# A change to a kernel

A Trainium2 kernel in raw Bass. Each change is traced through the code before it is run; then its result is given, and at the end why.

## The inputs

From the reference program:

~~~python
kernel_name = 'mk_gnn_ffn_d1_gnn_r8_44c12b'
~~~

The reference program's inputs, by name, type and shape:

~~~text
x: float32 [6250, 256]
src: int32 [106250]
dst: int32 [106250]
edge_type_400: int32 [106250]
L0_gnn_rel1: float32 [400, 256]
L0_gnn_W_in1: float32 [256, 256]
L0_gnn_W_out1: float32 [256, 256]
L0_gnn_W_loop1: float32 [256, 256]
L0_gnn_b1: float32 [256]
L0_gnn_rel2: float32 [400, 256]
L0_gnn_W_in2: float32 [256, 256]
L0_gnn_W_out2: float32 [256, 256]
L0_gnn_W_loop2: float32 [256, 256]
L0_gnn_b2: float32 [256]
L0_gnn_res: float32 [1]
L0_gnn_mu_w: float32 [256, 256]
L0_gnn_mu_b: float32 [256]
L0_ffn_Wr: float32 [256, 8]
L0_ffn_br: float32 [8]
L0_ffn_W1: float32 [8, 256, 512]
L0_ffn_b1: float32 [8, 512]
L0_ffn_W2: float32 [8, 512, 256]
L0_ffn_b2: float32 [8, 256]
L0_ffn_gamma: float32 [256]
L0_ffn_beta: float32 [256]
~~~

## The kernel

This version passes the check below. Parts that the changes do not touch are left out, as marked.

~~~python
from contextlib import ExitStack
import concourse.bass as bass
from concourse import mybir
ALU = mybir.AluOpType
ACT = mybir.ActivationFunctionType
F32 = mybir.dt.float32
I32 = mybir.dt.int32
U32 = mybir.dt.uint32
F32R = mybir.dt.float32r
AX_X = mybir.AxisListType.X
ds = bass.ds
P = 128
NODES, DIM = 6250, 256
DC = DIM // P
# ... lines 15 to 20 stand in the diff
RING = 16
GROUPS_IN_RING = RING // GROUP
TILES_HALF = -(-HALF // (P * RING)) * RING
TILES = 2 * TILES_HALF
GROUPS = TILES // GROUP
STEPS = TILES // RING
WIN = 80
# ... lines 28 to 30 left out
WINDOWS = -(-NODES // WIN)
ACC_W = NODES_PAD
assert NODES - 1 + WIN <= ACC_W
# ... lines 34 to 41 left out
HID = 512
HC = HID // P
EXPERTS = 8
TOP = 2
EPS = 1e-5
DEEP = 4
BUFS = 4
CAPACITY = float(-(-NODES * 5 // (4 * EXPERTS)))
def wait_past(eng, sem, value):
    if not isinstance(value, int) or value > 0:
        eng.wait_ge(sem, value)
def wait_apart(eng, sem, value, passed):
    if not isinstance(value, int) or value > 0:
        eng.wait_ge(sem, value)
        eng.sem_inc(passed, 1)
def over_chunks(eng, *stages, ring=2, deep=None):
    unroll = deep or ring
    def turn(c, step, q):
        for lag, stage in stages:
            if not isinstance(c, int) or 0 <= c - lag < CHUNKS:
# ... lines 62 to 69 left out
    with eng.Fori(apart, CHUNKS // unroll) as i:
        for q in range(unroll):
            turn(unroll * i + q, i, q)
    for c in range(CHUNKS // unroll * unroll, CHUNKS + last):
        turn(c, c // unroll, c % unroll)
class Scope:
# ... lines 76 to 82 left out
    def sb(self, name, shape, dt=F32):
        return self.ctx.enter_context(self.nc.sbuf_tensor(f"{self.name}_{name}", shape, dt))
    def ps(self, name, shape, dt=F32):
        return self.ctx.enter_context(self.nc.psum_tensor(f"{self.name}_{name}", shape, dt))
# ... lines 87 to 94 stand in the diff
    return pe.matmul(out, a[0], b[0], start=False, stop=last)
def phase_setup(nc, K, x, dst_tiles, src_tiles, res, emb, emb_t, types):
    with ExitStack() as ctx:
# ... lines 98 to 101 left out
        real = s.sb("real", [P, TILES])
# ... lines 103 to 112 left out
        e_t = s.sb("e_t", [P, BUFS, DC, CHUNK])
        stats = s.sb("stats", [P, BUFS, 2, 6])
        mv = s.sb("mv", [P, BUFS, 2, 2])
        rstd = s.sb("rstd", [P, BUFS, 2])
        tr = [s.ps(f"tr{b}", [P, DC, CHUNK]) for b in range(BUFS)]
# ... lines 118 to 127 left out
        mv_done = s.sem("mv_done")
        rstd_done = s.sem("rstd_done")
# ... lines 130 to 132 left out
        stored = [s.sem(f"stored{b}") for b in range(BUFS)]
# ... lines 134 to 136 left out
        def _(sp):
            sp.dma_start(dst_i[:], dst_tiles).then_inc(dst_in, 16)
            sp.dma_start(types_i[0:TYPE_ROWS], types.rearrange("(p k) -> p k", p=TYPE_ROWS)).then_inc(types_in, 16)
            sp.dma_start(K["res"][:], res.partition_broadcast(P)).then_inc(res_in, 16)
            sp.dma_start(K["src"][:], src_tiles).then_inc(src_in, 16)
            def load(c, b, n):
                wait_past(sp, emb_done, c + 1 - BUFS)
                sp.dma_start(x_rows[:, b], rows_of(x, c)).then_inc(x_in[b], 16)
            def store(c, b, n):
                sp.wait_ge(emb_done, c + 1)
                sp.dma_start(rows_of(emb, c), e_rows[:, b]).then_inc(stored[b], 16)
                sp.wait_ge(copied, c + 1)
                sp.dma_start(emb_t[ds(c, 1)].rearrange("o p f -> p (o f)"),
                             e_t[:, b].rearrange("p k n -> p (k n)")).then_inc(stored[b], 16)
# ... lines 151 to 153 left out
            for b in range(BUFS):
                sp.wait_ge(stored[b], 32 * -(-(CHUNKS - b) // BUFS))
        @block.gpsimd
        def _(pool):
# ... lines 158 to 161 left out
            pool.memset(K["minus_half"][:], -0.5).then_inc(consts, 1)
            pool.memset(K["eps"][:], EPS).then_inc(consts, 1)
# ... lines 164 to 175 left out
            def inverse_deviation(c, b, n):
                pool.wait_ge(mv_done, 2 * c + 2)
                wait_past(pool, emb_done, c + 1 - BUFS)
                pool.tensor_tensor(rstd[:, b], mv[:, b, :, 1], K["eps"][:], ALU.add).then_inc(rstd_done, 1)
                pool.wait_ge(rstd_done, 2 * c + 1)
                pool.tensor_tensor(rstd[:, b], rstd[:, b], K["minus_half"][:, 0:2], ALU.pow).then_inc(rstd_done, 1)
            over_chunks(pool, (0, inverse_deviation), ring=BUFS)
        @block.vector
        def _(dve):
# ... lines 185 to 204 left out
            def normalize(c, b, n):
# ... lines 206 to 208 left out
                for j in range(2):
                    ins = dve.tensor_scalar(e_rows[:, b, j], x_rows[:, b, j], mv[:, b, j, 0:1],
# ... lines 211 to 245 left out
            def copy(c, b, n):
                act.wait_ge(tr_done, c + 1)
                wait_past(act, stored[b], 32 * n)
                act.copy(e_t[:, b], tr[b][:]).then_inc(copied, 1)
# ... lines 250 to 272 left out
def phase_edges(nc, K, layer, nodes, rel):
    first = layer == 0
    with ExitStack() as ctx:
# ... lines 276 to 447 left out
        def _(pe):
# ... lines 449 to 492 left out
            def long():
                def sum_window(q):
                    for k in range(DC):
                        for part in (m_hi, m_lo):
                            for t in range(GROUP):
                                ins = pe.matmul(sums_t[0][:, k, :], part[:, q % 2, t, k * P:(k + 1) * P],
                                                sel_at(q, t, WIN), start=(part is m_hi and t == 0),
                                                stop=(part is m_lo and t == GROUP - 1))
                    if first:
                        for t in range(GROUP):
                            ins = pe.matmul(sums_t[0][:, DC, :], K["ones_r"][:], sel_at(q, t, WIN),
# ... lines 504 to 519 left out
def phase_dense(nc, K, layer, prev_t, next_t, next_rows, W_in, W_out, W_loop, b, tail=None):
    first = layer == 0
    with ExitStack() as ctx:
# ... lines 523 to 526 left out
        h_t = work[:, 0].rearrange("p b (k n) -> p b k n", k=DC)
        rows = work[:, 1].rearrange("p b (j d) -> p b j d", j=2)
        w = [s.sb(f"w{k}", [P, n_mat, DC, DIM], F32R) for k in range(2)]
        b_sb = s.sb("b", [P, DC])
        prev = s.sb("prev", [P, DEEP, DC, CHUNK])
        prev_parts = [s.sb(f"prev{k}", [P, 2, DC, CHUNK], F32R) for k in range(2)]
        scaled = [s.sb(f"scaled{k}", [P, 2, 2, DC, CHUNK], F32R) for k in range(2)]
        lin = [s.ps(f"lin{k}", [P, DC, CHUNK]) for k in range(2)]
        tr = [s.ps(f"tr{k}", [P, 2, DIM]) for k in range(2)]
        own = lin if first else [s.ps(f"own{k}", [P, DC, CHUNK]) for k in range(2)]
# ... lines 537 to 546 left out
        h_done = s.sem("h_done")
        tr_done = s.sem("tr_done")
        rows_done = s.sem("rows_done")
        rows_out = [s.sem(f"rows_out{k}") for k in range(2)]
# ... lines 551 to 555 left out
        else:
            x, mu_w, mu_b, x2_dram, xl_dram, Wr, br = tail
            route_in = s.sem("route_in")
            mub_sb = s.sb("mu_b", [P, DIM])
            xb = s.sb("xb", [P, DEEP, 2, DIM])
            x2 = xb
            h_parts = [s.sb(f"h{k}", [P, 2, DC, CHUNK], F32R) for k in range(2)]
            h_hi = s.sem("h_hi")
            h_lo = s.sem("h_lo")
            stats = s.sb("stats", [P, 2, 2, 6])
            mv = s.sb("mv", [P, 2, 2, 2])
            rstd = s.sb("rstd", [P, 2, 2])
            mu = [s.ps(f"mu{k}", [P, 2, DIM]) for k in range(2)]
            var = s.sb("var", [P, 2, 2])
            var_done = s.sem("var_done")
            minus_mean = s.sb("minus_mean", [P, 2, 2])
            x_in = [s.sem(f"x_in{k}") for k in range(DEEP)]
            normed = s.sem("normed")
            combined = s.sem("combined")
            centred = s.sem("centred")
            xb_done = s.sem("xb_done")
            mu_done = s.sem("mu_done")
            x2_done = s.sem("x2_done")
            stats_done = s.sem("stats_done")
            mv_done = s.sem("mv_done")
            rstd_done = s.sem("rstd_done")
            cols = K["zeros"][:].rearrange("p n k -> p (n k)").rearrange("p (k n) -> p k n", k=DC)
            cols_done = s.sem("cols_done")
            cols_hi = s.sem("cols_hi")
            cols_lo = s.sem("cols_lo")
            x2_out = [s.sem(f"x2_out{k}") for k in range(DEEP)]
        passed = s.sem("passed")
        act_passed = s.sem("act_passed")
# ... lines 589 to 591 left out
        def degrees(c):
            return K["deg"][:, ds(c * CHUNK, CHUNK)]
        def part(k, c):
            return K["ln_parts"][:, k, ds(c, 1)].rearrange("p o k n -> p (o k) n")
        def copies(c):
            return DC * (c + 1) + (DC if isinstance(c, int) and (c + 1) * CHUNK > NODES else 0)
        block = ctx.enter_context(nc.Block())
        def low_part(eng, h, c, b):
            eng.wait_ge(scaled_hi, 2 * c + h + 1)
            wait_past(eng, lin_done, c - 1)
            eng.tensor_tensor(scaled[1][:, b, h], sums(h, c).rearrange("p n k -> p k n"),
                              scaled[0][:, b, h].bitcast(F32), ALU.subtract).then_inc(scaled_lo[h], 1)
        @block.sync
        def _(sp):
            matrices = (W_in, W_out, W_loop) if first else (W_in, W_out, W_loop, mu_w)
# ... lines 607 to 611 left out
            if not first:
                sp.dma_start(mub_sb[:], mu_b.partition_broadcast(P)).then_inc(w_in, 16)
                sp.dma_start(K["wr"][:], Wr.rearrange("(c p) e -> p c e", p=P)).then_inc(route_in, 16)
                sp.dma_start(K["br"][:], br.partition_broadcast(P)).then_inc(route_in, 16)
            def load(c, b, n, d, m):
                wait_past(sp, h_done, c + 1 - DEEP)
                sp.dma_start(prev[:, d].rearrange("p k n -> p (k n)"),
                             prev_t[ds(c, 1)].rearrange("o p f -> p (o f)")).then_inc(prev_in[d], 16)
            def load_x(c, b, n, d, m):
                wait_apart(sp, rows_done, c + 1 - DEEP, sp_passed)
                wait_past(sp, x2_out[d], 16 * m)
                sp.dma_start(xb[:, d], rows_of(x, c)).then_inc(x_in[d], 16)
            def store_t(c, b, n, d, m):
                sp.wait_ge(h_done, c + 1)
                sp.dma_start(next_t[ds(c, 1)].rearrange("o p f -> p (o f)"),
# ... lines 627 to 638 stand in the diff
                over_chunks(sp, (0, load), (2, load_x), (5, store_x2), deep=DEEP)
            if not first:
                sp.wait_ge(route_in, 32)
            for k in range(2):
                times = (CHUNKS + 1 - k) // 2
                sp.wait_ge(rows_out[k], 16 * times)
                if first:
                    sp.wait_ge(t_out[k], 16 * times)
            if not first:
                for d in range(DEEP):
                    sp.wait_ge(x2_out[d], 16 * -(-(CHUNKS - d) // DEEP))
        @block.gpsimd
        def _(pool):
            def previous_low(c, b, n, d, m):
                pool.wait_ge(prev_hi, c + 1)
                wait_past(pool, lin_done, c - 1)
                pool.tensor_tensor(prev_parts[1][:, b], prev[:, d], prev_parts[0][:, b].bitcast(F32),
                                   ALU.subtract).then_inc(prev_lo, 1)
            def scaled_low(c, b, n, d, m):
                low_part(pool, 1, c, b)
            if first:
                over_chunks(pool, (1, scaled_low), (1, previous_low), deep=DEEP)
                return
            pool.wait_ge(w_in, 16 * (n_mat + 2))
# ... lines 663 to 671 stand in the diff
                                   ALU.add).then_inc(xb_done, 1)
# ... lines 673 to 684 stand in the diff
        def _(dve):
            if first:
                dve.tensor_scalar(K["deg"][:], K["deg"][:], 1.0, None, ALU.max).then_inc(clamped, 1)
                dve.wait_ge(clamped, 1)
            def scale(c, b, n, d, m):
                if first:
                    dve.reciprocal(degrees(c), degrees(c)).then_inc(normed, 1)
                    dve.wait_ge(normed, c + 1)
                for h in range(2):
                    dve.tensor_tensor(sums(h, c), sums(h, c), degrees(c).unsqueeze(2).to_broadcast([P, CHUNK, DC]),
                                      ALU.mult).then_inc(scaled_done, 1)
            def scaled_low(c, b, n, d, m):
                low_part(dve, 0, c, b)
                if not first:
                    low_part(dve, 1, c, b)
# ... lines 700 to 727 stand in the diff
                    dve.tensor_tensor(w[1][:].rearrange("p a c m -> p (a c m)"), w_raw,
                                      w[0][:].rearrange("p a c m -> p (a c m)").bitcast(F32),
                                      ALU.subtract).then_inc(w_split, 1)
            if first:
# ... lines 732 to 736 left out
        def _(pe):
            pe.wait_ge(w_split, 2)
            def linear(c, b, n, d, m):
                pe.wait_ge(prev_lo, c + 1)
                for h in range(2):
                    pe.wait_ge(scaled_lo[h], c + 1)
                if first:
# ... lines 744 to 764 stand in the diff
                ins.then_inc(tr_done, 1)
# ... lines 766 to 772 stand in the diff
                ins.then_inc(mu_done, 1)
            def to_columns(c, b, n, d, m):
# ... lines 775 to 781 stand in the diff
            if first:
                over_chunks(pe, (0, linear), (1, to_rows), deep=DEEP)
# ... lines 784 to 786 left out
        def _(act):
            def first_high(c, *place):
                if isinstance(c, int) and c == 0:
                    if first:
                        scaled_high(c, *place)
                    act.wait_ge(w_in, 16 * (n_mat + (1 if first else 2)))
                    act.copy(w[0][:].rearrange("p a c m -> p (a c m)"), w_raw).then_inc(w_split, 1)
            def previous_high(c, b, n, d, m):
                act.wait_ge(prev_in[d], 16 * (m + 1))
                wait_past(act, lin_done, c - 1)
                act.copy(prev_parts[0][:, b], prev[:, d]).then_inc(prev_hi, 1)
            def scaled_high(c, b, n, d, m):
                if not first:
                    wait_past(act, lin_done, c - 1)
                for h in range(2):
                    if first:
                        wait_apart(act, scaled_done, 2 * c + h + 1, act_passed)
                    act.copy(scaled[0][:, b, h], sums(h, c).rearrange("p n k -> p k n")).then_inc(scaled_hi, 1)
            def later_high(c, *place):
                if not isinstance(c, int) or c > 0:
                    scaled_high(c, *place)
# ... lines 808 to 819 stand in the diff
            def clear(c, b, n, d, m):
                for h in range(2):
                    wait_apart(act, scaled_lo[h], c + 1, act_passed)
                    act.copy(K["acc"][:, ds(h * ACC_W + c * CHUNK, CHUNK), :], K["zeros"][:]).then_inc(cleared, 1)
            def tanh(c, b, n, d, m):
                if first:
                    act.wait_ge(lin_done, c + 1)
                    wait_past(act, tr_done, c - 1)
# ... lines 828 to 851 stand in the diff
            else:
                over_chunks(act, (2, tanh), (0, previous_high), (2, h_high), (0, scaled_high), (0, first_high),
                            (4, normalize), (6, copy_columns), deep=DEEP)
def phase_ffn(nc, K, x2_dram, xl_dram, W1, b1, W2, b2, gamma, beta, out):
    with ExitStack() as ctx:
        s = Scope(nc, ctx, "ffn")
        U = TOP * HC
        area = K["in_deg"][:]
        used = 0
        def carve(*shape, part):
# ... lines 862 to 865 left out
            at = part[:, used:used + size]
            used += size
            names = " ".join("abc"[:len(shape)])
            return at.rearrange(f"p ({names}) -> p {names}", **dict(zip("abc", shape[:-1])))
        w1 = [carve(TOP, DC, HID, part=area) for _ in range(2)]
        w2 = [carve(TOP, HC, DIM, part=area), s.sb("w2_lo", [P, TOP, HC, DIM], F32R)[:]]
        mean_b = s.sb("mean_b", [P, DC, P])[:]
        work = s.sb("work", [P, TOP * (HC * DIM + DC * HID)])[:]
        used = 0
        w2_raw = carve(TOP, HC, DIM, part=work)
        w1_raw = carve(TOP, DC, HID, part=work)
        used = 0
        y = carve(2, 2, DIM, part=work)
        o = carve(2, 2, DIM, part=work)
        full = carve(2, U // 2, CHUNK, part=work)
        hid = [s.sb(f"hid{k}", [P, 2, U, CHUNK], F32R) for k in range(2)]
        b2_sb = s.sb("b2", [P, TOP, DIM])
        affine = s.sb("affine", [P, 3, DIM])
        xl = s.sb("xl", [P, 2, 2, DIM])
        x2 = s.sb("x2", [P, 2, 2, DIM])
        b1_sb = s.sb("b1", [P, TOP, HC])
        mean = s.sb("mean", [P, DC])
        lg = s.sb("lg", [P, EXPERTS])
        ex = s.sb("ex", [P, EXPERTS])
        rw = s.sb("rw", [P, EXPERTS])
        cap = s.sb("cap", [P, EXPERTS])
        one = s.sb("one", [P, 8])
# ... lines 893 to 898 stand in the diff
        up = [s.ps(f"up{k}", [P, 512]) for k in range(4)]
        down = [s.ps(f"down{k}", [P, 2, DIM]) for k in range(2)]
        route = s.ps("route", [P, 512])
        small_in = s.sem("small_in")
        routed = s.sem("routed")
        mean_ready = s.sem("mean_ready")
# ... lines 905 to 910 stand in the diff
        w1_hi = s.sem("w1_hi")
        w1_lo = s.sem("w1_lo")
# ... lines 913 to 915 left out
        rows_in = [s.sem(f"rows_in{k}") for k in range(2)]
        biased = s.sem("biased")
        up_done = s.sem("up_done")
        gelu_done = s.sem("gelu_done")
        hid_hi = s.sem("hid_hi")
        hid_lo = s.sem("hid_lo")
        down_done = s.sem("down_done")
        y_done = s.sem("y_done")
        stats_done = s.sem("stats_done")
        mv_done = s.sem("mv_done")
        rstd_done = s.sem("rstd_done")
        z_done = s.sem("z_done")
        g_done = s.sem("g_done")
        o_done = s.sem("o_done")
        stored = [s.sem(f"stored{k}") for k in range(2)]
        passed = s.sem("passed")
        block = ctx.enter_context(nc.Block())
        @block.sync
        def _(sp):
            sp.dma_start(affine[:, 0], gamma.partition_broadcast(P)).then_inc(small_in, 16)
            sp.dma_start(affine[:, 1], beta.partition_broadcast(P)).then_inc(small_in, 16)
            sp.wait_ge(top_ready, 1)
            chosen = [sp.value_load(top_i[0:1, k:k + 1], min_val=0, max_val=EXPERTS - 1) for k in range(TOP)]
            for k, e in enumerate(chosen):
                sp.dma_start(w1_raw[:, k], W1[ds(e, 1)].rearrange("o (c p) f -> p (o c) f", p=P)).then_inc(w1_in[k], 16)
                sp.dma_start(b1_sb[:, k], b1[ds(e, 1)].rearrange("o (c p) -> p (o c)", p=P),
                             allow_slow_non_contiguous=True).then_inc(b1_in, 16)
            for k, e in enumerate(chosen):
                sp.dma_start(w2_raw[:, k], W2[ds(e, 1)].rearrange("o (c p) d -> p (o c) d", p=P)).then_inc(experts_in, 16)
# ... lines 945 to 955 stand in the diff
        @block.gpsimd
        def _(pool):
            pool.wait_ge(small_in, 32)
# ... lines 959 to 974 stand in the diff
            links = 0
            def link(ins):
                nonlocal links
                links += 1
# ... lines 979 to 988 stand in the diff
                dve.wait_ge(exp_done, turn)
                link(dve.tensor_reduce(one[:, 1:2], ex[:], AX_X, ALU.add))
                link(dve.reciprocal(one[:, 2:3], one[:, 1:2]))
                link(dve.tensor_scalar(rw[:], ex[:], one[:, 2:3], None, ALU.mult))
# ... lines 993 to 1000 stand in the diff
            dve.tensor_tensor(lg[:, 0:1], top[:, 1:2], top[:, 0:1], ALU.subtract).then_inc(shifted, 1)
            dve.wait_ge(exp_done, 3)
            link(dve.tensor_scalar(one[:, 3:4], ex[:, 0:1], 1.0, None, ALU.add))
# ... lines 1004 to 1011 stand in the diff
            dve.tensor_scalar(affine[:, 2], b2_sb[:, 0], w_top[:, 0:1], None, ALU.mult).then_inc(weighted, 1)
            dve.wait_ge(weighted, 3)
            dve.scalar_tensor_tensor(affine[:, 2], b2_sb[:, 1], w_top[:, 1:2], affine[:, 2], ALU.mult,
                                     ALU.add).then_inc(weighted, 1)
            def w2_low(c, *place):
                if isinstance(c, int) and c == 0:
                    dve.wait_ge(w2_split, 1)
                    dve.tensor_tensor(w2[1], w2_raw, w2[0].bitcast(F32), ALU.subtract).then_inc(w2_split, 1)
            def low(half):
# ... lines 1021 to 1050 stand in the diff
            pe.wait_ge(mean_ready, 1)
            for k in range(DC):
                ins = pe.matmul(route[:, 0:EXPERTS], mean_b[:, k], K["wr"][:, k], start=(k == 0), stop=(k == DC - 1))
# ... lines 1054 to 1066 stand in the diff
                pe.wait_ge(hid_lo, 2 * c + 2)
# ... lines 1068 to 1074 stand in the diff
                                      u == 0, u == U - 1)
                ins.then_inc(down_done, 1)
            over_chunks(pe, (0, widen), (1, narrow))
        @block.scalar
        def _(act):
            for turn in range(2):
                act.wait_ge(shifted, turn + 1)
# ... lines 1082 to 1090 stand in the diff
                    act.wait_ge(weighted, 2)
                    act.copy(w2[0], w2_raw).then_inc(w2_split, 1)
            def gelu(half):
                def stage(c, b, n):
                    wait_past(act, hid_lo, 2 * c + half - 1)
# ... lines 1096 to 1109 stand in the diff
    emb = nc.dram_tensor("emb", [NODES_PAD, DIM], F32, kind="Internal").ap()
    emb_t = nc.dram_tensor("emb_t", [CHUNKS, P, DC * CHUNK], F32, kind="Internal").ap()
    h = nc.dram_tensor("h", [NODES_PAD, DIM], F32, kind="Internal").ap()
    h_t = nc.dram_tensor("h_t", [CHUNKS, P, DC * CHUNK], F32, kind="Internal").ap()
    x2 = nc.dram_tensor("x2", [NODES_PAD, DIM], F32, kind="Internal").ap()
    xl = nc.dram_tensor("xl", [NODES_PAD, DIM], F32, kind="Internal").ap()
    with ExitStack() as ctx:
        K = {}
        def keep(name, shape, dt=F32):
            K[name] = ctx.enter_context(nc.sbuf_tensor(name, shape, dt))
        for name, shape, alias, alias_shape in (("acc", [P, 2 * ACC_W, DC], "ln_parts", [P, 2, CHUNKS, DC, CHUNK]),
                                                ("deg", [P, ACC_W], "in_deg", [P, ACC_W])):
            at = -(-nc.sbuf_base // 32) * 32
            keep(name, shape)
            K[alias] = nc.alloc_sbuf_tensor_at(alias, alias_shape, F32R, offset=at)
            assert nc.sbuf_base == at + 4 * shape[1] * (shape[2] if len(shape) == 3 else 1)
# ... lines 1126 to 1130 left out
        keep("minus_half", [P, 2])
        keep("eps", [P, 2])
        keep("zeros", [P, CHUNK, DC])
        keep("node_iota", [P, WIN])
        keep("res", [P, 1])
        keep("node_sums", [P, DC, CHUNKS])
# ... lines 1137 to 1178 left out
~~~

## The check

Each version is built for the chip and then run in the instruction-level simulator with its race detector on. The run must end, and the outputs must be finite and agree with the reference within bounds. A version can fail by a data race, a semaphore race, a deadlock, NaN or inf, wrong values, a read of memory that it has not written, or a refusal by the build. The simulator fills memory that was never written with NaN and refuses most reads of bytes that still belong to an earlier tile.

## Change 1, to the kernel above

~~~diff
--- before.py
+++ after.py
@@ -15,6 +15,7 @@
 CHUNK = 2 * P
 CHUNKS = -(-NODES // CHUNK)
 NODES_PAD = CHUNKS * CHUNK
+LAST_PARTS = -(-(NODES - (CHUNKS - 1) * CHUNK) // P)
 EDGES = 106250
 HALF = EDGES // 2
 GROUP = 4
@@ -87,8 +88,12 @@
     def sem(self, name):
         self.sems.append(self.nc.alloc_semaphore(f"{self.name}_{name}"))
         return self.sems[-1]
-def rows_of(dram, c):
-    return dram[ds(c * CHUNK, CHUNK), :].rearrange("(j p) d -> p j d", p=P)
+def parts(c):
+    return LAST_PARTS if isinstance(c, int) and c == CHUNKS - 1 else 2
+def width(c):
+    return P * parts(c)
+def rows_of(dram, c, n=2):
+    return dram[ds(c * CHUNK, n * P), :].rearrange("(j p) d -> p j d", p=P)
 def product(pe, out, a, b, first=True, last=True):
     pe.matmul(out, a[1], b[0], start=first, stop=False)
     pe.matmul(out, a[0], b[1], start=False, stop=False)
@@ -627,12 +632,12 @@
                              h_t[:, b].rearrange("p k n -> p (k n)")).then_inc(t_out[b], 16)
             def store_rows(c, b, n, d, m):
                 sp.wait_ge(rows_done, c + 1)
-                sp.dma_start(rows_of(next_rows, c), rows[:, b]).then_inc(rows_out[b], 16)
+                sp.dma_start(rows_of(next_rows, c, parts(c)), rows[:, b, 0:parts(c)]).then_inc(rows_out[b], 16)
             def store_x2(c, b, n, d, m):
                 sp.wait_ge(x2_done, c + 1)
-                sp.dma_start(rows_of(x2_dram, c), x2[:, d]).then_inc(x2_out[d], 16)
+                sp.dma_start(rows_of(x2_dram, c, parts(c)), x2[:, d, 0:parts(c)]).then_inc(x2_out[d], 16)
                 sp.wait_ge(rows_done, c + 1)
-                sp.dma_start(rows_of(xl_dram, c), rows[:, b]).then_inc(rows_out[b], 16)
+                sp.dma_start(rows_of(xl_dram, c, parts(c)), rows[:, b, 0:parts(c)]).then_inc(rows_out[b], 16)
             if first:
                 over_chunks(sp, (0, load), (3, store_t), (4, store_rows), deep=DEEP)
             else:
@@ -663,9 +668,11 @@
             def inverse_deviation(c, b, n, d, m):
                 pool.wait_ge(var_done, 2 * c + 2)
                 wait_past(pool, rows_done, c - 1)
-                pool.tensor_tensor(rstd[:, b], var[:, b], K["minus_half"][:, 0:2], ALU.pow).then_inc(rstd_done, 1)
+                at = slice(0, parts(c))
+                pool.tensor_tensor(rstd[:, b, at], var[:, b, at], K["minus_half"][:, at], ALU.pow).then_inc(rstd_done, 1)
                 pool.wait_ge(rstd_done, c + 1)
-                pool.tensor_tensor(minus_mean[:, b], minus_mean[:, b], rstd[:, b], ALU.mult).then_inc(centred, 1)
+                pool.tensor_tensor(minus_mean[:, b, at], minus_mean[:, b, at], rstd[:, b, at], ALU.mult)\
+                    .then_inc(centred, 1)
             def add_bias(c, b, n, d, m):
                 pool.wait_ge(x_in[d], 16 * (m + 1))
                 pool.tensor_tensor(xb[:, d], xb[:, d], mub_sb[:].unsqueeze(1).to_broadcast([P, 2, DIM]),
@@ -673,12 +680,14 @@
             def columns_low(c, b, n, d, m):
                 pool.wait_ge(cols_done, copies(c))
                 pool.wait_ge(cols_hi, c + 1)
-                pool.tensor_tensor(part(1, c), cols, part(0, c).bitcast(F32),
+                at = slice(0, width(c))
+                pool.tensor_tensor(part(1, c)[:, :, at], cols[:, :, at], part(0, c)[:, :, at].bitcast(F32),
                                    ALU.subtract).then_inc(cols_lo, 1)
             def h_low(c, b, n, d, m):
                 pool.wait_ge(h_hi, c + 1)
                 wait_past(pool, mu_done, c - 1)
-                pool.tensor_tensor(h_parts[1][:, b], h_t[:, b], h_parts[0][:, b].bitcast(F32),
+                at = slice(0, width(c))
+                pool.tensor_tensor(h_parts[1][:, b, :, at], h_t[:, b, :, at], h_parts[0][:, b, :, at].bitcast(F32),
                                    ALU.subtract).then_inc(h_lo, 1)
             over_chunks(pool, (4, inverse_deviation), (0, previous_low), (2, h_low), (2, add_bias), (6, columns_low), deep=DEEP)
         @block.vector
@@ -700,28 +709,32 @@
             def combine(c, b, n, d, m):
                 dve.wait_ge(lin_done, c + 1)
                 wait_past(dve, h_lo, c - 1)
-                dve.tensor_tensor(h_t[:, b], lin[b][:], degrees(c).unsqueeze(1).to_broadcast([P, DC, CHUNK]),
+                at = slice(0, width(c))
+                dve.tensor_tensor(h_t[:, b, :, at], lin[b][:, :, at],
+                                  degrees(c)[:, at].unsqueeze(1).to_broadcast([P, DC, width(c)]),
                                   ALU.mult).then_inc(normed, 1)
                 dve.wait_ge(normed, c + 1)
-                dve.tensor_tensor(h_t[:, b], h_t[:, b], own[b][:], ALU.add).then_inc(combined, 1)
+                dve.tensor_tensor(h_t[:, b, :, at], h_t[:, b, :, at], own[b][:, :, at], ALU.add).then_inc(combined, 1)
             def residual(c, b, n, d, m):
                 dve.wait_ge(tanh_done, DC * c + DC)
-                dve.scalar_tensor_tensor(h_t[:, b], h_t[:, b], K["res"][:, 0:1], prev[:, d], ALU.mult,
-                                         ALU.add).then_inc(h_done, 1)
+                at = slice(0, width(c))
+                dve.scalar_tensor_tensor(h_t[:, b, :, at], h_t[:, b, :, at], K["res"][:, 0:1], prev[:, d, :, at],
+                                         ALU.mult, ALU.add).then_inc(h_done, 1)
             def moments(c, b, n, d, m):
                 dve.wait_ge(mu_done, c + 1)
                 dve.wait_ge(xb_done, c + 1)
-                dve.tensor_tensor(x2[:, d], xb[:, d], mu[b][:], ALU.add).then_inc(x2_done, 1)
+                at = slice(0, parts(c))
+                dve.tensor_tensor(x2[:, d, at], xb[:, d, at], mu[b][:, at], ALU.add).then_inc(x2_done, 1)
                 dve.wait_ge(x2_done, c + 1)
-                for j in range(2):
+                for j in range(parts(c)):
                     dve.bn_stats(stats[:, b, j], x2[:, d, j]).then_inc(stats_done, 1)
                 wait_past(dve, rows_done, c - 1)
-                for j in range(2):
+                for j in range(parts(c)):
                     wait_apart(dve, stats_done, 2 * c + 1 + j, passed)
                     dve.bn_aggr(mv[:, b, j], stats[:, b, j]).then_inc(mv_done, 1)
-                dve.wait_ge(mv_done, 2 * c + 2)
-                dve.tensor_scalar(var[:, b], mv[:, b, :, 1], EPS, None, ALU.add).then_inc(var_done, 1)
-                dve.tensor_scalar(minus_mean[:, b], mv[:, b, :, 0], -1.0, None, ALU.mult).then_inc(var_done, 1)
+                dve.wait_ge(mv_done, 2 * c + parts(c))
+                dve.tensor_scalar(var[:, b, at], mv[:, b, at, 1], EPS, None, ALU.add).then_inc(var_done, 1)
+                dve.tensor_scalar(minus_mean[:, b, at], mv[:, b, at, 0], -1.0, None, ALU.mult).then_inc(var_done, 1)
             def weights_low(c, *place):
                 if isinstance(c, int) and c == 0:
                     dve.wait_ge(w_split, 1)
@@ -744,21 +757,22 @@
                     wait_past(pe, tanh_done, 2 * c - 2)
                 else:
                     wait_past(pe, combined, c - 1)
+                at = slice(0, width(c))
                 for o in range(DC):
                     cols = slice(o * P, (o + 1) * P)
                     for k in range(DC):
-                        product(pe, own[b][:, o, :], [v[:, 2, k, cols] for v in w],
-                                [v[:, b, k] for v in prev_parts], k == 0, not first and k == DC - 1)
+                        product(pe, own[b][:, o, at], [v[:, 2, k, cols] for v in w],
+                                [v[:, b, k, at] for v in prev_parts], k == 0, not first and k == DC - 1)
                     for h in range(2):
                         for k in range(DC):
-                            ins = product(pe, lin[b][:, o, :], [v[:, h, k, cols] for v in w],
-                                          [v[:, b, h, k] for v in scaled], not first and h == 0 and k == 0,
+                            ins = product(pe, lin[b][:, o, at], [v[:, h, k, cols] for v in w],
+                                          [v[:, b, h, k, at] for v in scaled], not first and h == 0 and k == 0,
                                           h == 1 and k == DC - 1)
                 ins.then_inc(lin_done, 1)
             def to_rows(c, b, n, d, m):
                 pe.wait_ge(h_done, c + 1)
                 wait_past(pe, rows_done, c - 1)
-                for j in range(2):
+                for j in range(parts(c)):
                     for k in range(DC):
                         ins = pe.transpose(tr[b][:, j, k * P:(k + 1) * P], h_t[:, b, k, j * P:(j + 1) * P],
                                            K["ident"][:])
@@ -766,7 +780,7 @@
             def project(c, b, n, d, m):
                 pe.wait_ge(h_lo, c + 1)
                 wait_past(pe, x2_done, c - 1)
-                for j in range(2):
+                for j in range(parts(c)):
                     for k in range(DC):
                         ins = product(pe, mu[b][:, j, :], [v[:, b, k, j * P:(j + 1) * P] for v in h_parts],
                                       [v[:, 3, k, :] for v in w], k == 0, k == DC - 1)
@@ -775,7 +789,7 @@
                 pe.wait_ge(rows_done, c + 1)
                 wait_past(pe, cols_hi, c - 1)
                 for k in range(DC):
-                    for j in range(2):
+                    for j in range(parts(c)):
                         ins = pe.transpose(tr[b][:, k, j * P:(j + 1) * P], rows[:, b, j, k * P:(k + 1) * P],
                                            K["ident"][:])
                 ins.then_inc(tr_done, 1)
@@ -808,12 +822,13 @@
             def h_high(c, b, n, d, m):
                 act.wait_ge(h_done, c + 1)
                 wait_past(act, mu_done, c - 1)
-                act.copy(h_parts[0][:, b], h_t[:, b]).then_inc(h_hi, 1)
+                at = slice(0, width(c))
+                act.copy(h_parts[0][:, b, :, at], h_t[:, b, :, at]).then_inc(h_hi, 1)
             def normalize(c, b, n, d, m):
                 act.wait_ge(centred, c + 1)
                 wait_past(act, tr_done, c - 1)
                 wait_past(act, rows_out[b], 16 * n)
-                for j in range(2):
+                for j in range(parts(c)):
                     ins = act.activation(rows[:, b, j], x2[:, d, j], ACT.Identity, bias=minus_mean[:, b, j:j + 1],
                                          scale=rstd[:, b, j:j + 1])
                 ins.then_inc(rows_done, 1)
@@ -828,24 +843,26 @@
                     wait_past(act, t_out[b], 16 * n)
                 else:
                     act.wait_ge(combined, c + 1)
+                at = slice(0, width(c))
                 for o in range(DC):
-                    act.activation(h_t[:, b, o], lin[b][:, o, :] if first else h_t[:, b, o], ACT.Tanh,
+                    act.activation(h_t[:, b, o, at], lin[b][:, o, at] if first else h_t[:, b, o, at], ACT.Tanh,
                                    bias=b_sb[:, o:o + 1]).then_inc(tanh_done, 1)
             def copy_rows(c, b, n, d, m):
                 act.wait_ge(tr_done, c + 1)
                 wait_past(act, rows_out[b], 16 * n)
-                act.copy(rows[:, b], tr[b][:]).then_inc(rows_done, 1)
+                act.copy(rows[:, b, 0:parts(c)], tr[b][:, 0:parts(c)]).then_inc(rows_done, 1)
             def copy_columns(c, b, n, d, m):
                 act.wait_ge(tr_done, c + 1)
                 wait_past(act, cols_lo, c)
                 whole = not isinstance(c, int) or (c + 1) * CHUNK <= NODES
                 real = CHUNK if whole else NODES - c * CHUNK
+                at = slice(0, width(c))
                 for k in range(DC):
                     act.activation(cols[:, k, 0:real], tr[b][:, k, 0:real], ACT.Copy,
                                    accum_out=K["node_sums"][:, k, ds(c, 1)]).then_inc(cols_done, 1)
                     if not whole:
-                        act.copy(cols[:, k, real:], tr[b][:, k, real:]).then_inc(cols_done, 1)
-                act.copy(part(0, c), tr[b][:]).then_inc(cols_hi, 1)
+                        act.copy(cols[:, k, real:width(c)], tr[b][:, k, real:width(c)]).then_inc(cols_done, 1)
+                act.copy(part(0, c)[:, :, at], tr[b][:, :, at]).then_inc(cols_hi, 1)
             if first:
                 over_chunks(act, (3, tanh), (1, first_high), (1, later_high), (1, previous_high), (4, copy_rows),
                             (2, clear), deep=DEEP)
@@ -893,6 +910,7 @@
         top = s.sb("top", [P, 8])
         top_i = s.sb("top_i", [P, 8], U32)
         w_top = s.sb("w_top", [P, TOP])
+        first_gelu = s.sb("first_gelu", [P, 1])
         stats = s.sb("stats", [P, 2, 2, 6])
         mv = s.sb("mv", [P, 2, 2, 2])
         rstd = s.sb("rstd", [P, 2, 2])
@@ -905,6 +923,7 @@
         logits_done = s.sem("logits_done")
         shifted = s.sem("shifted")
         exp_done = s.sem("exp_done")
+        warm = s.sem("warm")
         top_ready = s.sem("top_ready")
         w1_in = [s.sem(f"w1_in{k}") for k in range(TOP)]
         b1_in = s.sem("b1_in")
@@ -945,11 +964,12 @@
                 sp.dma_start(b2_sb[:, k], b2[ds(e, 1)].rearrange("o d -> (o d)").partition_broadcast(P)).then_inc(experts_in, 16)
             def load(c, b, n):
                 wait_past(sp, o_done, c - 1)
-                sp.dma_start(xl[:, b], rows_of(xl_dram, c)).then_inc(rows_in[b], 16)
-                sp.dma_start(x2[:, b], rows_of(x2_dram, c)).then_inc(rows_in[b], 16)
+                at = slice(0, parts(c))
+                sp.dma_start(xl[:, b, at], rows_of(xl_dram, c, parts(c))).then_inc(rows_in[b], 16)
+                sp.dma_start(x2[:, b, at], rows_of(x2_dram, c, parts(c))).then_inc(rows_in[b], 16)
             def store(c, b, n):
                 sp.wait_ge(o_done, c + 1)
-                sp.dma_start(rows_of(out, c), o[:, b]).then_inc(stored[b], 16)
+                sp.dma_start(rows_of(out, c, parts(c)), o[:, b, 0:parts(c)]).then_inc(stored[b], 16)
             over_chunks(sp, (0, load), (2, store))
             for k in range(2):
                 sp.wait_ge(stored[k], 16 * ((CHUNKS + 1 - k) // 2))
@@ -959,16 +979,17 @@
             pool.wait_ge(weighted, 4)
             def add_bias(c, b, n):
                 pool.wait_ge(rows_in[b], 32 * (n + 1))
-                pool.tensor_tensor(xl[:, b], xl[:, b], affine[:, 2].unsqueeze(1).to_broadcast([P, 2, DIM]),
-                                   ALU.add).then_inc(biased, 1)
-                pool.tensor_tensor(x2[:, b], x2[:, b], affine[:, 1].unsqueeze(1).to_broadcast([P, 2, DIM]),
-                                   ALU.add).then_inc(biased, 1)
+                at = slice(0, parts(c))
+                for v, k in ((xl, 2), (x2, 1)):
+                    pool.tensor_tensor(v[:, b, at], v[:, b, at], affine[:, k].unsqueeze(1).to_broadcast([P, parts(c), DIM]),
+                                       ALU.add).then_inc(biased, 1)
             def inverse_deviation(c, b, n):
-                pool.wait_ge(mv_done, 2 * c + 2)
+                at = slice(0, parts(c))
+                pool.wait_ge(mv_done, 2 * c + parts(c))
                 wait_past(pool, z_done, 2 * c - 2)
-                pool.tensor_tensor(rstd[:, b], mv[:, b, :, 1], K["eps"][:], ALU.add).then_inc(rstd_done, 1)
+                pool.tensor_tensor(rstd[:, b, at], mv[:, b, at, 1], K["eps"][:, at], ALU.add).then_inc(rstd_done, 1)
                 pool.wait_ge(rstd_done, 2 * c + 1)
-                pool.tensor_tensor(rstd[:, b], rstd[:, b], K["minus_half"][:, 0:2], ALU.pow).then_inc(rstd_done, 1)
+                pool.tensor_tensor(rstd[:, b, at], rstd[:, b, at], K["minus_half"][:, at], ALU.pow).then_inc(rstd_done, 1)
             over_chunks(pool, (0, add_bias), (0, inverse_deviation))
         @block.vector
         def _(dve):
@@ -979,10 +1000,9 @@
                 ins.then_inc(routed, 1)
                 dve.wait_ge(routed, links)
             link(dve.tensor_reduce(mean[:], K["node_sums"][:], AX_X, ALU.add))
-            link(dve.tensor_scalar(mean[:], mean[:], 1.0 / NODES, None, ALU.mult))
             dve.tensor_copy(mean_b, mean[:].unsqueeze(2).to_broadcast([P, DC, P])).then_inc(mean_ready, 1)
             dve.wait_ge(logits_done, 1)
-            link(dve.tensor_tensor(lg[:], route[:, 0:EXPERTS], K["br"][:], ALU.add))
+            link(dve.scalar_tensor_tensor(lg[:], route[:, 0:EXPERTS], 1.0 / NODES, K["br"][:], ALU.mult, ALU.add))
             def softmax(turn):
                 link(dve.tensor_reduce(one[:, 0:1], lg[:], AX_X, ALU.max))
                 dve.tensor_scalar(lg[:], lg[:], one[:, 0:1], None, ALU.subtract).then_inc(shifted, 1)
@@ -993,8 +1013,7 @@
             softmax(1)
             link(dve.tensor_scalar(cap[:], rw[:], float(NODES), CAPACITY, ALU.mult, ALU.max))
             link(dve.reciprocal(cap[:], cap[:]))
-            link(dve.tensor_scalar(cap[:], cap[:], CAPACITY, None, ALU.mult))
-            link(dve.tensor_tensor(lg[:], rw[:], cap[:], ALU.mult))
+            link(dve.scalar_tensor_tensor(lg[:], cap[:], CAPACITY, rw[:], ALU.mult, ALU.mult))
             softmax(2)
             link(dve.max(top[:], rw[:]))
             dve.max_index(top_i[:], top[:], rw[:]).then_inc(top_ready, 1)
@@ -1004,8 +1023,11 @@
             link(dve.reciprocal(w_top[:, 0:1], one[:, 3:4]))
             link(dve.tensor_tensor(w_top[:, 1:2], ex[:, 0:1], w_top[:, 0:1], ALU.mult))
             for k in range(TOP):
-                dve.wait_ge(w1_hi, k + 1)
-                dve.tensor_tensor(w1[1][:, k], w1_raw[:, k], w1[0][:, k].bitcast(F32), ALU.subtract).then_inc(w1_lo, 1)
+                for half in range(2):
+                    dve.wait_ge(w1_hi, 2 * k + half + 1)
+                    at = slice(half * HID // 2, (half + 1) * HID // 2)
+                    dve.tensor_tensor(w1[1][:, k, :, at], w1_raw[:, k, :, at], w1[0][:, k, :, at].bitcast(F32),
+                                      ALU.subtract).then_inc(w1_lo, 1)
             dve.wait_ge(experts_in, 64)
             for k in range(TOP):
                 dve.tensor_scalar(w2_raw[:, k], w2_raw[:, k], w_top[:, k:k + 1], None, ALU.mult).then_inc(weighted, 1)
@@ -1021,30 +1043,33 @@
                 def stage(c, b, n):
                     dve.wait_ge(hid_hi, 2 * c + half + 1)
                     at = slice(half * U // 2, (half + 1) * U // 2)
-                    dve.tensor_tensor(hid[1][:, b, at], full[:, half], hid[0][:, b, at].bitcast(F32),
+                    to = slice(0, width(c))
+                    dve.tensor_tensor(hid[1][:, b, at, to], full[:, half, :, to], hid[0][:, b, at, to].bitcast(F32),
                                       ALU.subtract).then_inc(hid_lo, 1)
                 return stage
             def moments(c, b, n):
                 dve.wait_ge(down_done, c + 1)
                 dve.wait_ge(biased, 2 * c + 2)
-                dve.tensor_tensor(y[:, b], down[b][:], xl[:, b], ALU.add).then_inc(y_done, 1)
+                at = slice(0, parts(c))
+                dve.tensor_tensor(y[:, b, at], down[b][:, at], xl[:, b, at], ALU.add).then_inc(y_done, 1)
                 dve.wait_ge(y_done, c + 1)
-                for j in range(2):
+                for j in range(parts(c)):
                     dve.bn_stats(stats[:, b, j], y[:, b, j]).then_inc(stats_done, 1)
-                for j in range(2):
+                for j in range(parts(c)):
                     wait_apart(dve, stats_done, 2 * c + 1 + j, passed)
                     dve.bn_aggr(mv[:, b, j], stats[:, b, j]).then_inc(mv_done, 1)
             def finish(c, b, n):
                 dve.wait_ge(rstd_done, 2 * c + 2)
-                for j in range(2):
+                at = slice(0, parts(c))
+                for j in range(parts(c)):
                     dve.tensor_scalar(y[:, b, j], y[:, b, j], mv[:, b, j, 0:1], rstd[:, b, j:j + 1],
                                       ALU.subtract, ALU.mult).then_inc(z_done, 1)
-                dve.wait_ge(z_done, 2 * c + 2)
-                dve.tensor_tensor(y[:, b], y[:, b], affine[:, 0].unsqueeze(1).to_broadcast([P, 2, DIM]),
+                dve.wait_ge(z_done, 2 * c + parts(c))
+                dve.tensor_tensor(y[:, b, at], y[:, b, at], affine[:, 0].unsqueeze(1).to_broadcast([P, parts(c), DIM]),
                                   ALU.mult).then_inc(g_done, 1)
                 dve.wait_ge(g_done, c + 1)
                 wait_past(dve, stored[b], 16 * n)
-                dve.tensor_tensor(o[:, b], y[:, b], x2[:, b], ALU.add).then_inc(o_done, 1)
+                dve.tensor_tensor(o[:, b, at], y[:, b, at], x2[:, b, at], ALU.add).then_inc(o_done, 1)
             over_chunks(dve, (2, moments), (0, low(0)), (2, finish), (0, low(1)), (0, w2_low))
         @block.tensor
         def _(pe):
@@ -1054,13 +1079,14 @@
             ins.then_inc(logits_done, 1)
             def widen(c, b, n):
                 for u in range(U):
-                    if isinstance(c, int) and c == 0 and u % HC == 0:
-                        pe.wait_ge(w1_lo, u // HC + 1)
+                    if isinstance(c, int) and c == 0 and u % (HC // 2) == 0:
+                        pe.wait_ge(w1_lo, u // (HC // 2) + 1)
                     wait_past(pe, gelu_done, U * c + u - 3)
                     for k in range(DC):
-                        ins = product(pe, up[u % 4][:, 0:CHUNK],
+                        ins = product(pe, up[u % 4][:, 0:width(c)],
                                       [w[:, u // HC, k, (u % HC) * P:(u % HC + 1) * P] for w in w1],
-                                      [K["ln_parts"][:, part, ds(c, 1), k].rearrange("p o n -> p (o n)") for part in range(2)],
+                                      [K["ln_parts"][:, part, ds(c, 1), k, 0:width(c)].rearrange("p o n -> p (o n)")
+                                       for part in range(2)],
                                       k == 0, k == DC - 1)
                     ins.then_inc(up_done, 1)
             def narrow(c, b, n):
@@ -1068,7 +1094,7 @@
                 wait_past(pe, y_done, c - 1)
                 if isinstance(c, int) and c == 0:
                     pe.wait_ge(w2_split, 2)
-                for j in range(2):
+                for j in range(parts(c)):
                     for u in range(U):
                         ins = product(pe, down[b][:, j, :], [h[:, b, u, j * P:(j + 1) * P] for h in hid],
                                       [w[:, u // HC, u % HC] for w in w2],
@@ -1082,9 +1108,12 @@
                 act.activation(ex[:], lg[:], ACT.Exp).then_inc(exp_done, 1)
             act.wait_ge(shifted, 3)
             act.activation(ex[:, 0:1], lg[:, 0:1], ACT.Exp).then_inc(exp_done, 1)
+            act.activation(first_gelu[:], K["eps"][:, 0:1], ACT.Gelu).then_inc(warm, 1)
             for k in range(TOP):
                 act.wait_ge(w1_in[k], 16)
-                act.copy(w1[0][:, k], w1_raw[:, k]).then_inc(w1_hi, 1)
+                for half in range(2):
+                    at = slice(half * HID // 2, (half + 1) * HID // 2)
+                    act.copy(w1[0][:, k, :, at], w1_raw[:, k, :, at]).then_inc(w1_hi, 1)
             act.wait_ge(b1_in, 16 * TOP)
             def w2_high(c, *place):
                 if isinstance(c, int) and c == 0:
@@ -1096,14 +1125,15 @@
                     for v in range(U // 2):
                         u = half * U // 2 + v
                         act.wait_ge(up_done, U * c + u + 1)
-                        act.activation(full[:, half, v], up[u % 4][:, 0:CHUNK], ACT.Gelu,
+                        act.activation(full[:, half, v, 0:width(c)], up[u % 4][:, 0:width(c)], ACT.Gelu,
                                        bias=b1_sb[:, u // HC, u % HC:u % HC + 1]).then_inc(gelu_done, 1)
                 return stage
             def high(half):
                 def stage(c, b, n):
                     act.wait_ge(gelu_done, U * c + (half + 1) * U // 2)
                     wait_past(act, down_done, c - 1)
-                    act.copy(hid[0][:, b, half * U // 2:(half + 1) * U // 2], full[:, half]).then_inc(hid_hi, 1)
+                    to = slice(0, width(c))
+                    act.copy(hid[0][:, b, half * U // 2:(half + 1) * U // 2, to], full[:, half, :, to]).then_inc(hid_hi, 1)
                 return stage
             over_chunks(act, (0, gelu(0)), (0, high(0)), (0, gelu(1)), (0, high(1)), (0, w2_high))
 def build(nc, a, out):
~~~

### Trace

**Step 1. The diff in order.**
- Constants: `LAST_PARTS`.
- Helpers: `parts(c)`, `width(c)`, and `rows_of(dram, c, n=2)`.
- Dense sync: `store_rows` and `store_x2` narrow `rows`, `x2`, and the row stores to DRAM.
- Dense gpsimd: `rstd`, `minus_mean`, `columns_low` and `h_low` narrowed.
- Dense vector: `combine`, `residual` and `moments` narrowed; the `mv_done` wait changes.
- Dense tensor: `linear`, `to_rows`, `project` and `to_columns` narrowed (PSUM `lin`, `own`, `tr`, `mu`).
- Dense scalar: `h_high`, `normalize`, `tanh`, `copy_rows` and `copy_columns` narrowed.
- FFN allocation: `first_gelu` [P,1] and semaphore `warm`.
- FFN sync: loads and stores narrowed.
- FFN gpsimd: bias and deviation narrowed; the `mv_done` wait changes.
- FFN routing: 1/NODES moves past the matmul, and two `cap` operations are fused.
- FFN `w1` split: `w1_hi` and `w1_lo` go from 2 to 4 increments each.
- FFN vector, tensor and scalar chunk stages narrowed; an extra Gelu added.

**Step 2. Is chunk 24 always a Python int?** CHUNKS = ceil(6250/256) = 25. The last chunk holds 6250 − 6144 = 106 nodes, so `LAST_PARTS` = 1 and width(24) = 128. `parts` narrows only when c is an int. Unroll 4 gives `CHUNKS // unroll * unroll` = 24, and unroll 2 also gives 24. The Fori reaches c = 23 at most, so any lagged chunk in it is below 24. Chunk 24 comes only from `for c in range(24, CHUNKS + last)`, where c − lag is an int. All engines agree: 2 parts for chunks 0 to 23 and 1 part for 24. No chunk follows 24, so no later chunk inherits a half-filled slot.

**Step 3. Dense counts at c = 24.** `moments` issues one bn_stats, bringing `stats_done` to 48 + 1 = 49. Its wait is 2·24 + 1 + 0 = 49. One bn_aggr brings `mv_done` to 49, and the wait is 48 + parts = 49. At c = 12 that wait is 26 against 26 increments. `var_done` still gets two per chunk, so the gpsimd wait of 50 is met. `rstd_done` and `centred` get one each, reaching 25. `tanh_done` still gets DC per chunk, so 50 meets `DC * c + DC`. `copies(24)` = 2·25 + 2 = 52; `copy_columns` gives 48 over whole chunks, then 2 for each of two k, which is 52. These all close.

**Step 4. Unwritten bytes inside dense.** For c = 24, `linear` writes `lin` and `own` columns 0:128 of each o. `combine`, `tanh` and `residual` read only those. In the bank, each o and k==0 start clears bits over the whole bank, but the o = 0 group has finished by then, and bits are cleared rather than data. The narrower extent does not change the order of groups. `to_rows` or `to_columns` fills half of `tr`, and the copies take `0:parts(c)` or `[:, :, at]`. The real columns are 0:106 and the rest 106:128, so `cols[:, :, 0:128]` is fully covered before `columns_low` waits for 52. `project` fills mu j = 0, and the `x2` add reads `mu[b][:, 0:1]`.

**Step 5. Does a full-width reader remain?** `store_t` still sends `h_t[:, b]` whole. In the first layer b = 0 at chunk 24, and columns 128:256 hold chunk 22's finite result. Their last writer is `residual` at chunk 22, behind `h_done` 23, while the store waits for 25. The second layer loads that whole block into `prev` and `previous_high` copies it whole, but `linear` multiplies only `at`. The stale half dies there, and it is initialized.

**Step 6. DRAM rows 6272 to 6399.** `h`, `x2` and `xl` no longer get these rows. FFN `load` takes `rows_of(xl_dram, c, parts(c))`, rows 6144 to 6271 only. The gather from `h` is in left-out lines; real node indices are below 6250 and so land in written rows. The value used for padding edges is not printed. Rows 6272 and above of `out` also stay unwritten; the 6250 nodes are covered up to row 6271. Whether padding rows are compared is not shown.

**Step 7. FFN activations.** `ln_parts` of chunk 24 is written in columns 0:128 and `widen` reads `0:width(c)`. The `"p o n -> p (o n)"` group has o of size 1, so a shorter n is still one run. `up`, `full` and `hid` carry the same 128 columns through Gelu, `high` and `low`. `narrow` reads hid columns 0:128 for j = 0 and writes down j = 0. `y`, `x2` and `o` use part 0, and `store` sends `o[:, b, 0:1]`. Source and destination shapes match as [P,1,DIM].

**Step 8. FFN counts.** The `mv_done` wait at gpsimd is 49 with 49 given. `z_done` is 48 + 1, waited at 49. The gpsimd guard `z_done, 2 * c - 2` asks 46 at c = 24. `biased` gets two per chunk through the two-turn loop, so 50 is met. `rows_in` gets 32 per load and `stored` 16. None depends on part count.

**Step 9. The `w1` halves.** ACT increments `w1_hi` to 1..4 in the order (k, half). DVE waits for 2k + half + 1 and subtracts the same slice 0:256 or 256:512. PE, with HC = 4, waits at u = 0, 2, 4, 6 for 1, 2, 3, 4. Units u = 0, 1 use columns 0:256 of expert 0; u = 6 uses columns 256:384 of expert 1 after 4. Could PE's `gelu_done` guard close a cycle? At u = 6 it needs 3. ACT finishes all four copies before any gelu stage, and DVE's subtracts precede its chunk stages. No engine waits backwards.

**Step 10. Routing arithmetic.** `mean` now holds sums. Route × 1/NODES + br equals the old logits up to rounding. The instruction has one PSUM tensor input and `br` in SBUF, within the one-PSUM-input rule on the Trainium skill's PSUM page. `link` waits for the reduce before `tensor_copy`. The second fusion is (cap·CAPACITY)·rw, the same product; the earlier Exp reads of `lg` are behind `exp_done`. `links` counts itself at trace time, so a removed link leaves no stale wait value.

**Step 11. The extra Gelu.** It reads `K["eps"][:, 0:1]`, set in setup by `pool.memset(K["eps"][:], EPS)`, and writes its own `first_gelu`, which nobody reads. `warm` has one increment and no wait. Is its scope-end clear ordered? ACT does many later activations; the Trainium skill's PSUM page calls the ScalarE queue strict FIFO. DVE consumes those later results. The clear itself is in left-out lines. The SBUF growth is small, and the total cannot be formed.

**Step 12. Operands.** gpsimd touches only SBUF (`rstd`, `cols`, `h_parts`, `xl`). Slices of `degrees(c)` and `part(k, c)` are applied to access patterns, and `[P, parts(c), DIM]` broadcasts match their outputs. `at` in `copy_columns` does not displace `cols`.

**Step 13. Weighing.** No fault emerges. The riskiest new access is `hid` and `ln_parts` in chunk 24, whose upper halves may hold bytes nobody wrote for it. It is closed by `K["ln_parts"][:, part, ds(c, 1), k, 0:width(c)]` and `for j in range(parts(c))`. The remaining doubt is the unprinted treatment of padding edges and padding output rows. The forecast is a pass.

Verdict before the run: it passes the check (chance of passing: 85 in 100).

### Result

The version failed with a data race.

~~~text
RaceCondition: Single-core race (core 0)
WRITE(ffn_work) without proper synchronization with prior op READ(ffn_work) which is DVE instruction #3022, but this WRITE is only synchronized with DVE instructions through #3021.
Prior Instruction I-45119 : DVE TensorTensor wait:S[ffn_w1_hi]>=2 out=[dt.float32r@in_deg_50_set+2304:[[6400, 128], [512, 2], [1, 256]]] in=[dt.float32@ffn_work_set+2304:[[4096, 128], [512, 2], [1, 256]], dt.float32@in_deg_50_set+256:[[6400, 128], [512, 2], [1, 256]]] op=AluOpType.subtract  update:S[ffn_w1_lo]++1
Current Instruction I-46180 : ACT Activation wait:S[ffn_up_done]>=2 out=[dt.float32@ffn_work_set+2304:[[4096, 128], [1, 256]]] in=[dt.float32@ffn_up1_set:[[512, 128], [1, 256]], dt.float32@ffn_b1_set+1:[[8, 128], [1, 1]], 1, 0] func=ActivationFunctionType.Gelu  update:S[ffn_gelu_done]++1
~~~

## Trying a fix

The message names the DVE subtract waiting for `w1_hi` 2, instruction #3022, which reads `ffn_work` from 2304, and the chunk 0 Gelu waiting for `up_done` 2, which writes `ffn_work` from 2304. `full` is carved over `w1_raw`, both from column 2048. Thus `full[:, 0, 1]` covers columns 256:512 of the first row block of expert 0, the second half. Before, u = 0 awaited the whole expert. Now `u % (HC // 2) == 0` makes u = 0 wait only for `w1_lo` 1 and u = 1 for nothing more, so only #3021 is ordered. Units 4 and 5 repeat this for expert 1: waited 3, needed 4. A repair must order both subtracts before `up_done` of units 1 and 5; PE waits do both, leaving units 0 and 4 early.

~~~diff
--- before.py
+++ after.py
@@ -1080,6 +1080,6 @@
             def widen(c, b, n):
                 for u in range(U):
-                    if isinstance(c, int) and c == 0 and u % (HC // 2) == 0:
-                        pe.wait_ge(w1_lo, u // (HC // 2) + 1)
+                    if isinstance(c, int) and c == 0 and u % HC < 2:
+                        pe.wait_ge(w1_lo, 2 * (u // HC) + u % HC + 1)
                     wait_past(pe, gelu_done, U * c + u - 3)
                     for k in range(DC):
~~~

PE now waits for 1, 2, 3 and 4 at u = 0, 1, 4 and 5. Gelu of units 1, 3, 5 and 7 overwrites second halves and follows those waits through `up_done`; units 0, 2, 4 and 6 overwrite first halves, already read. The four increments do not depend on any Gelu stage, so no cycle forms, and no space is added. The remaining risk is a second fault after this point, in the narrowed last chunk or the padding rows. Chance of passing: 88 in 100.

The patched version passed the check.

The patched version passed, which confirms the cure; it was not run on a chip. It keeps all four half splits. It gives up some overlap: the products of units 1 and 5 now wait for a second half they do not read. "A repair must order both subtracts before `up_done`" is too strong, since ACT could itself wait for `w1_lo` 2 and 4 before those Gelu writes.

## Why change 1 failed

The rule is that storage may be overwritten only behind its last reader. It comes from the aliasing in the code and from the Trainium skill's architecture page, by which unsynchronised access by parallel engines is a real hazard. Before the change one `w1_lo` increment covered a whole expert, so PE's wait at u = 0 or 4 protected all four Gelu writes behind it. ACT's copies for expert 1, and for expert 1's own second half the Gelu stages before unit 5, probably give DVE time on a chip, so damage there is unclear (not run).

The trace in hindsight. Step 9 went wrong. It matched the `w1_hi` and `w1_lo` counts to the columns that PE reads from `w1`, then asked only about a cycle: "No engine waits backwards." It assumed that the increments served only PE's operands. Its remark that ACT finishes its four copies first says nothing of DVE's reads of `w1_raw`.

The printed carve lines show the second role: `used = 0` is set again on the same `work` before `y`, `o` and `full`. Following each Gelu write back through `up_done` to its `w1_lo` count would have exposed the unread slice.

Step 7 followed `full` by shape only and never asked what its bytes held before. Step 13 accordingly named the wrong riskiest access. The chunk counts in steps 3 and 8 recount correctly: 49, 50, 52, and 46 for the `z_done` guard.

To carry over. When one completion increment is split into finer ones, list every buffer whose reuse the coarse increment protected, including aliases carved from the same storage. Then check that each overwriting instruction still waits, directly or through another engine, for the last reader of its exact bytes.
